# A change to a kernel

A Trainium2 kernel in raw Bass. Each change is traced through the code before it is run; then its result is given, and at the end why.

## The inputs

The reference program's inputs, by name, type and shape:

~~~text
L0_attn_x: float32 [4, 1024, 1024]
L0_attn_Wq: float32 [1024, 1024]
L0_attn_Wk: float32 [256, 1024]
L0_attn_Wv: float32 [256, 1024]
L0_attn_Wo: float32 [1024, 1024]
L0_ffn_in_gamma: float32 [1024]
L0_ffn_in_beta: float32 [1024]
L0_ffn_agg_w: float32 [1024, 1024]
L0_ffn_agg_b: float32 [1024]
L0_ffn_pn_gamma: float32 [1024]
L0_ffn_pn_beta: float32 [1024]
L0_ffn_d1_w: float32 [1024, 4096]
L0_ffn_d1_b: float32 [4096]
L0_ffn_d2_w: float32 [4096, 1024]
L0_ffn_d2_b: float32 [1024]
L0_ffn_bc_w: float32 [1024, 1024]
L0_ffn_bc_b: float32 [1024]
L0_ffn_gate_w: float32 [1024, 1024]
L0_ffn_gate_b: float32 [1024]
L0_ffn_out_gamma: float32 [1024]
L0_ffn_out_beta: float32 [1024]
~~~

## The kernel

This version passes the check below. Parts that the changes do not touch are left out, as marked.

~~~python
from contextlib import ExitStack
import concourse.bass as bass
from concourse import mybir
F32 = mybir.dt.float32
F32R = mybir.dt.float32r
ACT = mybir.ActivationFunctionType
ALU = mybir.AluOpType
AX = mybir.AxisListType
P = 128
B, T, C = 4, 1024, 1024
HEADS, KV, HS = 16, 4, 64
WINDOW, SINK = 512, 4
HID = 4096
KB = C // P
TB = T // P
HB = HID // P
BANK = 512
WB = WINDOW // P
WIDE = (WB + 1) * P
NEG = -3.0e38
SCALE = HS ** -0.5
# ... lines 22 to 26 left out
GROUP = HEADS // KV
UNITS = KV * TB
PT_SLOTS = 8
# ... lines 30 to 37 left out
def blocks_of(qb):
    return min(qb + 1, WB + 1)
# ... lines 40 to 44 left out
def ln_statistics(dve, ln, n, src, rows, st, mv):
    for half in range(2):
        last = dve.bn_stats(st[0:rows, half, :], src[:, half * BANK:(half + 1) * BANK])
# ... lines 48 to 57 left out
def ln_apply(dve, ln, n, dst, src, mv, rstd, rows):
    dve.wait_ge(ln.rstd_done, n + 1)
    return dve.tensor_scalar(dst, src, mv[0:rows, 0:1], rstd[0:rows, 0:1], ALU.subtract, ALU.mult)
def prepare_weights(nc, WT, Wq, Wk, Wv):
    SLOTS = 4
    with ExitStack() as ctx:
        def sb(name, shape, dt):
            return ctx.enter_context(nc.sbuf_tensor(name, shape, dt))
        def sem(name):
            return ctx.enter_context(nc.semaphore(name))
        raw = [sb(f"w_raw{s}", [P, C], F32) for s in range(SLOTS)]
        split = [sb(f"w_split{s}", [P, 2, C], F32R) for s in range(SLOTS)]
        ident = sb("w_ident", [P, P], F32)
        turned = [ctx.enter_context(nc.psum_tensor(f"w_turned{s}", [P, C], F32)) for s in range(SLOTS)]
# ... lines 72 to 79 left out
        with nc.Block() as block:
            @block.sync
            def _(sp):
# ... lines 83 to 89 left out
            def _(pool):
                pool.memset(ident[:, :], 0.0).then_inc(zeroed, 1)
                pool.wait_ge(zeroed, 1)
                pool.affine_select(out=ident[:, :], in_=ident[:, :], compare_op=ALU.not_equal, fill=1.0,
                                   base=0, pattern=[[-1, P]], channel_multiplier=1).then_inc(ident_ready, 1)
            @block.tensor
            def _(pe):
                pe.wait_ge(ident_ready, 1)
                for t in range(O0):
# ... lines 99 to 102 left out
                    for c in range(KB):
                        last = pe.transpose(turned[s][:, bass.ts(c, P)], raw[s][:, bass.ts(c, P)], ident[:, :])
                    last.then_inc(transposed, 1)
            @block.scalar
            def _(act):
                for t in range(SLOTS):
                    act.dma_start(raw[t][:, :], source(t)).then_inc(raw_loaded[t], 16)
                for t in range(O0):
# ... lines 111 to 114 left out
                    act.activation(split[s][:, 0, :], turned[s][:, :], ACT.Copy).then_inc(hi_ready, 1)
# ... lines 116 to 118 left out
            def _(dve):
                for t in range(O0):
                    s = t % SLOTS
                    dve.wait_ge(hi_ready, t + 1)
                    dve.tensor_tensor(split[s][:, 1, :], turned[s][:, :], split[s][:, 0, :].bitcast(F32),
                                      ALU.subtract).then_inc(lo_ready, 1)
def unit_of(s):
    return s // TB, s % TB
def has_sink(qb):
    return qb > WB
def turns_of(qb):
    return blocks_of(qb) + has_sink(qb)
def turns_before(u):
    b, s = divmod(u, UNITS)
    whole = sum(turns_of(qb) for qb in range(TB))
    return (KV * b + s // TB) * whole + sum(turns_of(qb) for qb in range(s % TB))
def blocks_before(u):
    b, s = divmod(u, UNITS)
    whole = sum(blocks_of(qb) for qb in range(TB))
    return (KV * b + s // TB) * whole + sum(blocks_of(qb) for qb in range(s % TB))
def unit_with_block(m):
    whole = sum(blocks_of(qb) for qb in range(TB))
    u, left = TB * (m // whole), m % whole
    while left >= blocks_of(u % TB):
        left -= blocks_of(u % TB)
        u += 1
    return u
def attend(nc, WT, Y, BC, x, in_gamma, in_beta, agg_w, agg_b, pn_gamma, pn_beta, d1_w, d1_b, d2_w, d2_b,
           bc_w, bc_b):
    with ExitStack() as ctx:
        def sb(name, shape, dt=F32):
            return ctx.enter_context(nc.sbuf_tensor(name, shape, dt))
        def ps(name, cols):
            return ctx.enter_context(nc.psum_tensor(name, [P, cols], F32))
# ... lines 153 to 158 stand in the diff
        k_hi = sb("k_hi", [P, KV, TB, P + SINK], F32R)
        k_lo = sb("k_lo", [P, KV, TB, P + SINK], F32R)
        v = sb("v", [P, TB, KV, HS])
        q = sb("q", [P, GROUP, T], F32R)
        q_hi, q_lo = q[:, 0:GROUP // 2, :], q[:, GROUP // 2:GROUP, :]
        kw = q[:, :, :].rearrange("p h t -> p (h t)").rearrange("p (m n) -> p m n", m=K_TILES)
        probs = sb("probs", [P, 2 * GROUP, WIDTH])
        probs_flat = probs[:, :, :].rearrange("p h n -> p (h n)")
        xn = [probs_flat[:, C * t:C * t + C] for t in range(2)]
        pt = sb("pt", [P, PT_SLOTS, GROUP, P])
        mask = sb("mask", [P, WIDTH])
        mask4 = sb("mask4", [P, WIDE])
        y = [sb(f"y{n}", [P, 2 * P]) for n in range(2)]
        neg_max, row_sum, inv_sum = (sb(n, [P, 2 * GROUP]) for n in ("neg_max", "row_sum", "inv_sum"))
        ident = sb("ident", [P, P])
        fold = sb("fold", [P, 2, B])
        st = [sb(f"st{s}", [P, 2, 6]) for s in range(2)]
        mv = [sb(f"mv{s}", [P, 2]) for s in range(2)]
        rstd = [sb(f"rstd{s}", [P, 2]) for s in range(2)]
        eps_x, eps_ffn, minus_half = sb("eps_x", [P, 1]), sb("eps_ffn", [P, 1]), sb("minus_half", [P, 1])
        fw = [sb(f"fw{s}", [P, 4 * BANK]) for s in range(2)]
        rows = sb("rows", [P, BANK])
        small_rows = sb("small_rows", [P, C + KV * HS])
# ... lines 182 to 190 stand in the diff
        h_pre = sb("h_pre", [P, HB, B])
        cols = sb("cols", [P, HB * B + COLS - B])
        cols_view = cols[:, 0:HB * B].rearrange("p (k b) -> p k b", b=B)
        s_ps = [ps(f"s_ps{n}", 2 * BANK) for n in range(2)]
        t_ps = [ps(f"t_ps{n}", BANK) for n in range(2)]
        o_ps, j_ps = ps("o_ps", BANK), ps("j_ps", BANK)
# ... lines 197 to 202 left out
        kw_loaded = sem("kw_loaded")
        fw_loaded = [sem(f"fw_loaded{s}") for s in range(2)]
        y_stored = [sem(f"y_stored{n}") for n in range(2)]
        bc_stored = sem("bc_stored")
        filled, masks_ready, ident_ready, fold_ready = (sem("filled"), sem("masks_ready"), sem("ident_ready"),
                                                        sem("fold_ready"))
# ... lines 209 to 215 stand in the diff
        inv_ready, normed = sem("inv_ready"), sem("normed")
        turned, pt_ready, pv_done, y_ready = sem("turned"), sem("pt_ready"), sem("pv_done"), sem("y_ready")
        fw_used, rows_ready, f_turned = sem("fw_used"), sem("rows_ready"), sem("f_turned")
        summed = sem("summed")
        t_rows_ready, cols_ready = sem("t_rows_ready"), sem("cols_ready")
        hid_turned, hid_ready, gelu_done = sem("hid_turned"), sem("hid_ready"), sem("gelu_done")
# ... lines 222 to 242 left out
        for s in range(2 * TB + 2, UNITS):
            TILES_AT[s] = [s]
        HIDDEN_AT = {TB: 0, 2 * TB: 1}
        SUMS = 2 * TB + UNITS - 2 * TB - 1
# ... lines 247 to 250 left out
        def piece_at(s):
            half, part = divmod(s, 4)
            piece = 2 * half + 2 + part // 2
            return (piece, *FILL[part]) if piece < 4 * KV else None
# ... lines 255 to 257 left out
        def piece_bank(piece):
            return t_ps[1] if piece == 1 else j_ps
        Q_LNS, LNS = 2, TB + 1
        with nc.Block() as block:
            @block.sync
            def _(sp):
                def fw_load(n):
# ... lines 265 to 269 left out
                    dst = fw[n % 2][:, :].rearrange("p (two n) -> p two n", two=2) if two else fw[n % 2][:, :]
                    sp.dma_start(dst, fw_source(n)).then_inc(fw_loaded[n % 2], 16)
# ... lines 272 to 278 left out
                def store_y(b, s):
                    g, qb = unit_of(s)
                    u = UNITS * b + s
                    sp.wait_ge(y_ready, u + 1)
                    sp.dma_start(Y[TB * b + qb, :, 2 * g:2 * g + 2, :],
# ... lines 284 to 300 left out
                for b in range(B):
# ... lines 302 to 305 left out
                    for s in range(UNITS + 2):
                        if 1 <= s < UNITS + 1:
                            for _ in TILES_AT[s - 1]:
                                fw_load(n)
                                n += 1
                        if s % TB in (2, 4) and s < UNITS:
                            g, slot = s // TB, s % TB // 2 - 1
                            sp.wait_ge(q_full, 4 * KV * b + 4 * g + 2 + slot + 1)
                            if g + 1 < KV:
# ... lines 315 to 317 left out
                        if s == UNITS and b + 1 < B:
                            sp.wait_ge(scores_ready, GROUP * UNITS * (b + 1))
# ... lines 320 to 330 left out
                for n in range(2):
                    sp.wait_ge(y_stored[n], 16 * B * UNITS // 2)
            @block.gpsimd
            def _(pool):
                pool.memset(small_rows[:, :], 0.0).then_inc(rows_zeroed, 1)
                pool.memset(ident[:, :], 0.0)
# ... lines 337 to 343 left out
                pool.affine_select(out=ident[:, :], in_=ident[:, :], compare_op=ALU.not_equal, fill=1.0,
                                   base=0, pattern=[[-1, P]], channel_multiplier=1).then_inc(ident_ready, 1)
                for m in (mask, mask4):
                    pool.affine_select(out=m[:, 0:P], in_=m[:, 0:P], compare_op=ALU.is_ge, fill=NEG,
                                       base=-1, pattern=[[1, P]], channel_multiplier=-1)
                    pool.affine_select(out=m[:, WB * P:WIDE], in_=m[:, WB * P:WIDE], compare_op=ALU.is_ge, fill=NEG,
# ... lines 350 to 355 stand in the diff
                    for t in range(TB):
                        if t >= 2:
                            pool.wait_ge(x_turned, TB * b + t - 1)
                        elif b:
                            pool.wait_ge(turned, turns_before(UNITS * b - 1))
                        pool.dma_start(xn[t % 2], x[b, bass.ts(t, P), :]).then_inc(x_loaded[t % 2], 16)
                        if t >= 1:
                            ln_rstd(pool, ln, Q_LNS + LNS * b + t - 1, mv[(t - 1) % 2], rstd[(t - 1) % 2], P, eps_x,
                                    minus_half)
                    ln_rstd(pool, ln, Q_LNS + LNS * b + TB - 1, mv[(TB - 1) % 2], rstd[(TB - 1) % 2], P, eps_x,
                            minus_half)
                    ln_rstd(pool, ln, Q_LNS + LNS * b + TB, mv[0], rstd[0], B, eps_ffn, minus_half)
                    pool.wait_ge(v_ready, TB * b + 1)
# ... lines 369 to 376 stand in the diff
                            last = pool.tensor_copy(k[:, :, block_no, P:P + SINK], k[:, :, 0, 0:SINK])
                    last.then_inc(k_sink_ready, 1)
            @block.scalar
            def _(act):
                def copy_rows(tiles):
                    act.wait_ge(fw_used, tiles)
                    act.activation(rows[:, :], f_ps[:, :], ACT.Copy).then_inc(rows_ready, 1)
                def x_high(b, t):
                    act.wait_ge(x_turned, TB * b + t + 1)
                    act.activation(x_hi[:, :, bass.ts(t, P)], s_ps[t % 2][:, :].rearrange("p (k n) -> p k n", n=P),
                                   ACT.Copy).then_inc(x_hi_ready, 1)
                def v_copy(b, t):
                    act.wait_ge(v_full, TB * b + t + 1)
                    act.activation(v[:, t, :, :], t_ps[0][:, 0:KV * HS].rearrange("p (g d) -> p g d", d=HS),
                                   ACT.Copy).then_inc(v_ready, 1)
                def k_copies(b, n):
                    m, ch = n % 2, n // 2
                    act.wait_ge(k_full, 4 * b + n + 1)
                    for head in range(2):
                        for half in range(2):
                            last = act.activation(k_hi[HS * half:HS * half + HS, 2 * m + head, 4 * ch:4 * ch + 4, 0:P],
                                                  (j_ps, t_ps[1])[m][HS * head:HS * head + HS, :]
                                                  .rearrange("p (k n) -> p k n", n=P), ACT.Copy)
                    last.then_inc(k_hi_ready, 1)
                def q_copies(b, piece):
                    pair, ch = piece % 2, piece // 2 % 2
                    act.wait_ge(q_full, 4 * KV * b + piece + 1)
                    act.activation(q_hi[:, pair, bass.ts(ch, BANK)], piece_bank(piece)[:, :], ACT.Copy
                                   ).then_inc(q_hi_ready, 1)
                def take_turned(b, s, i):
                    _, qb = unit_of(s)
# ... lines 408 to 423 stand in the diff
                    width = blocks_of(qb) * P + (SINK if has_sink(qb) else 0)
                    slot = GROUP * (u % 2) + head
                    act.wait_ge(masked, GROUP * u + head + 1)
                    act.activation(probs[:, slot, 0:width], probs[:, slot, 0:width], ACT.Exp,
# ... lines 428 to 434 stand in the diff
                    for i in range(6):
                        if i < n:
                            take_turned(b, s - 1, i)
                        if i in (1, 2, 4, 5) and s < UNITS:
                            exponentials(b, s, i - 1 - (i > 3))
                    if piece_end(s) is not None and s < UNITS:
                        q_copies(b, piece_end(s))
                for b in range(B):
# ... lines 443 to 449 left out
                            k_copies(b, 1)
                            if b == 0:
                                copy_rows(AGG_TILES)
                    k_copies(b, 2)
                    k_copies(b, 3)
                    q_copies(b, 0)
# ... lines 456 to 462 stand in the diff
                copy_rows(FW_ALL)
            @block.tensor
            def _(pe):
                pe.wait_ge(ident_ready, 1)
                pe.wait_ge(fold_ready, 1)
                def turn_rows(n):
                    pe.wait_ge(t_rows_ready, n + 1)
                    for k in range(KB):
                        last = pe.matmul(f_cols[:, B * k:B * k + B], small_rows[0:64, bass.ts(k, P)],
                                         ident[0:64, COLS:COLS + B], start=True, stop=True)
                    last.then_inc(f_turned, 1)
                def ffn_tile(n, first, start, stop):
                    pe.wait_ge(fw_loaded[n % 2], 16 * (n // 2) + 16)
                    for j in range(4):
                        last = pe.matmul(f_ps[COLS * j:COLS * j + COLS, :], cols[:, B * first[j]:B * first[j] + COLS],
                                         fw[n % 2][:, bass.ts(j, BANK)], start=start, stop=stop)
# ... lines 479 to 481 left out
                def fold_rows(n):
                    pe.wait_ge(rows_ready, n + 1)
                    if 0 < n < 1 + 3 * B:
                        pe.wait_ge(y_ready, UNITS * (n // 3))
# ... lines 486 to 488 left out
                def turn(b, t):
# ... lines 490 to 492 left out
                    elif b:
                        pe.wait_ge(masked, GROUP * UNITS * b)
                    for c in range(KB):
                        last = pe.transpose(s_ps[t % 2][:, bass.ts(c, P)], xn[t % 2][:, bass.ts(c, P)], ident[:, :])
                    last.then_inc(x_turned, 1)
                def v_proj(b, t):
                    pe.wait_ge(x_lo_ready, TB * b + t + 1)
                    if t == 0:
                        pe.wait_ge(vw_loaded, 32 * b + 32)
                        if b:
                            pe.wait_ge(pt_ready, turns_before(UNITS * b))
                    else:
                        pe.wait_ge(v_ready, TB * b + t)
                    for c in range(KB):
                        for xs, wp in ((x_hi, 0), (x_hi, 1), (x_lo, 0)):
                            last = pe.matmul(t_ps[0][:, 0:KV * HS], xs[:, c, bass.ts(t, P)],
                                             w[:, :, wp * C + c * P:wp * C + c * P + P],
                                             start=(c == 0 and xs is x_hi and wp == 0), stop=(c == KB - 1 and xs is x_lo))
                    last.then_inc(v_full, 1)
                def proj(out, weights, ch, a, z):
                    for i in range(a, z):
                        c, m = divmod(i, 3)
                        wp, xs = ((0, x_hi), (0, x_lo), (1, x_hi))[m]
                        last = pe.matmul(out[:, :], weights[:, wp * C + c * P:wp * C + c * P + P],
                                         xs[:, c, bass.ts(ch, BANK)], start=i == 0, stop=i == STEPS - 1)
                    return last
                def k_proj(b, n):
                    m, ch = n % 2, n // 2
                    if n == 0:
                        pe.wait_ge(kw_loaded, 32 * b + 32)
                        if b:
                            pe.wait_ge(y_ready, UNITS * b)
# ... lines 525 to 528 left out
                    proj((j_ps, t_ps[1])[m], kw[:, m, :], ch, 0, STEPS).then_inc(k_full, 1)
                def q_proj(b, piece, a, z):
                    g, ch, pair = piece // 4, piece // 2 % 2, piece % 2
                    if a == 0:
                        if ch == 0:
                            pe.wait_ge(w_loaded[pair], 16 * (KV * b + g) + 16)
                        if piece < 2:
                            pe.wait_ge(k_lo_ready, 4 * b + 3 + piece)
                        else:
                            pe.wait_ge(q_lo_ready, 4 * KV * b + piece)
# ... lines 539 to 541 left out
                def scores(b, s, pair):
                    g, qb = unit_of(s)
                    u = UNITS * b + s
                    n = blocks_of(qb)
                    if s % 4 == 0:
                        pe.wait_ge(q_lo_ready, 4 * KV * b + 2 * (s // 4) + pair + 1)
                    if s == 0 and pair == 0:
                        pe.wait_ge(k_lo_ready, 4 * b + 4)
                    if s == WB + 1 and pair == 0:
                        pe.wait_ge(k_sink_ready, b + 1)
                    if s or pair:
                        pe.wait_ge(masked, GROUP * u + 2 * pair)
                    first = qb - n + 1
                    pieces = [(0, slice(first, first + min(n, WB)), P)]
                    if n > WB:
                        pieces.append((BANK, slice(qb, qb + 1), P + (SINK if has_sink(qb) else 0)))
                    for o, blocks, keys in pieces:
                        width = (blocks.stop - blocks.start) * keys
                        for m, (qs, k) in enumerate(((q_hi, k_hi), (q_hi, k_lo), (q_lo, k_hi))):
                            for head in range(2):
                                h = slice(HS * head, HS * head + HS)
                                last = pe.matmul(s_ps[head][:, o:o + width], qs[h, pair, bass.ts(qb, P)],
                                                 k[h, g, blocks, 0:keys], start=m == 0, stop=m == 2)
                    last.then_inc(scores_ready, 2)
                def turn_probs(b, s, i):
                    _, qb = unit_of(s)
                    u = UNITS * b + s
                    if i == 0:
                        pe.wait_ge(normed, GROUP * u + GROUP)
                    if turns_before(u) + i >= 2:
# ... lines 572 to 581 stand in the diff
                    u = UNITS * b + s
                    n = blocks_of(qb)
                    if s == 0:
                        pe.wait_ge(v_ready, TB * b + TB)
                    if u:
                        pe.wait_ge(y_ready, u)
                    pe.wait_ge(summed, sums_before(b, min(s + 2, UNITS)))
# ... lines 589 to 595 stand in the diff
                            lhs, rhs = v[:, qb - n + 1 + i, g, :], pt[:, (blocks_before(u) + i) % PT_SLOTS, :, :]
                        else:
                            lhs, rhs = v_sink[:, g, :], pt_sink[u % 2]
                        for half in range(2):
                            last = pe.matmul(o_ps[HS * half:HS * half + HS, 0:2 * P], lhs, rhs[:, half::2, :],
                                             start=i == 0, stop=i == turns_of(qb) - 1)
                    last.then_inc(pv_done, 1)
                def turn_hidden(b, s, half):
                    pe.wait_ge(rows_ready, 1 + 3 * b + half + 1)
                    pe.wait_ge(y_ready, UNITS * b + s - 1)
                    spread = ident[:, :].rearrange("p (j n) -> p j n", n=COLS)[:, :, 0:B]
                    for i in range(4):
                        last = pe.matmul(f_ps[:, 4 * B * i:4 * B * i + 4 * B], rows[:, bass.ts(i, P)], spread,
                                         start=True, stop=True)
                    last.then_inc(hid_turned, 1)
                def ffn_step(b, s):
                    if UNITS * b + s > 1:
                        pe.wait_ge(y_ready, UNITS * b + s - 1)
# ... lines 614 to 628 left out
                def step(b, s):
                    turns = turns_of(unit_of(s - 1)[1]) if s else 0
                    fill = piece_at(s)
                    a, z = fill[1:] if fill else (0, 0)
                    early = a > 0
                    for i in range(max(turns, GROUP)):
# ... lines 635 to 642 left out
                        if a < z and (early or i >= 2):
                            more = min(z, a + (3 if early else 2))
                            q_proj(b, fill[0], a, more)
                            a = more
                    if a < z:
                        q_proj(b, fill[0], a, z)
# ... lines 649 to 651 left out
                for b in range(B):
# ... lines 653 to 671 left out
                    for s in range(UNITS):
                        step(b, s)
                    for i in range(6):
                        turn_probs(b, UNITS - 1, i)
                        if i < 2 and b + 1 < B:
                            turn(b + 1, i)
                    values(b, UNITS - 1)
# ... lines 679 to 685 left out
            def _(dve):
                dve.wait_ge(ident_ready, 1)
                for ch in range(2):
                    last = dve.tensor_reduce(
                        fold[:, ch, :], ident[:, :].rearrange("p (k c n) -> p c n k", k=2, c=2)[:, ch, 0:B, :], AX.X, ALU.add)
                last.then_inc(fold_ready, 1)
                def scale_cols(gamma, n):
                    dve.wait_ge(f_turned, n + 1)
                    for k in range(KB):
                        last = dve.tensor_scalar(cols_view[:, k, :], f_cols[:, B * k:B * k + B],
                                                 affine[:, gamma, k:k + 1], affine[:, gamma + 1, k:k + 1],
                                                 ALU.mult, ALU.add)
                    last.then_inc(cols_ready, 1)
                def add_rows(n, dst, carry):
                    dve.wait_ge(folded, n + 1)
                    for ch in range(2):
                        part = bass.ts(ch, BANK)
                        out = dst[:, part] if carry is None else rows[COLS * ch:COLS * ch + B, :]
# ... lines 704 to 706 left out
                    if carry is not None:
                        last.then_inc(biased, 1)
                        dve.wait_ge(biased, n)
                        for ch in range(2):
                            part = bass.ts(ch, BANK)
                            dve.tensor_tensor(dst[:, part], carry[:, part], rows[COLS * ch:COLS * ch + B, :],
# ... lines 713 to 719 left out
                def x_low(b, t):
                    dve.wait_ge(x_hi_ready, TB * b + t + 1)
                    dve.tensor_tensor(x_lo[:, :, bass.ts(t, P)], s_ps[t % 2][:, :].rearrange("p (k n) -> p k n", n=P),
                                      x_hi[:, :, bass.ts(t, P)].bitcast(F32), ALU.subtract).then_inc(x_lo_ready, 1)
                def k_low(b, n):
                    m, ch = n % 2, n // 2
                    dve.wait_ge(k_hi_ready, 4 * b + n + 1)
                    for head in range(2):
                        h = slice(HS * head, HS * head + HS)
                        for half in range(2):
                            last = dve.tensor_tensor(
                                k_lo[HS * half:HS * half + HS, 2 * m + head, 4 * ch:4 * ch + 4, 0:P],
                                (j_ps, t_ps[1])[m][h, :].rearrange("p (k n) -> p k n", n=P),
                                k_hi[h, 2 * m + head, 4 * ch:4 * ch + 4, 0:P].bitcast(F32), ALU.subtract)
                    last.then_inc(k_lo_ready, 1)
                def q_low(b, piece):
                    pair, ch = piece % 2, piece // 2 % 2
                    dve.wait_ge(q_hi_ready, 4 * KV * b + piece + 1)
                    dve.tensor_tensor(q_lo[:, pair, bass.ts(ch, BANK)], piece_bank(piece)[:, :],
                                      q_hi[:, pair, bass.ts(ch, BANK)].bitcast(F32), ALU.subtract
                                      ).then_inc(q_lo_ready, 1)
                def mask_scores(b, s, head):
                    _, qb = unit_of(s)
                    u = UNITS * b + s
                    n = blocks_of(qb) * P
                    width = n + (SINK if has_sink(qb) else 0)
                    m = mask4[:, 0:n] if qb == WB else mask[:, WIDE - n:WIDE - n + width]
                    slot = GROUP * (u % 2) + head
                    if u == 0 and head == 0:
                        dve.wait_ge(masks_ready, 3)
                    dve.wait_ge(scores_ready, GROUP * u + head + 1)
                    dve.tensor_tensor_reduce(out=probs[:, slot, 0:width], in0=s_ps[head % 2][:, 0:width], in1=m,
                                             scale=-SCALE, scalar=-NEG, op0=ALU.add, op1=ALU.min,
                                             accum_out=neg_max[:, slot:slot + 1]).then_inc(masked, 1)
                def invert(b, s, pair):
                    u = UNITS * b + s
                    part = slice(GROUP * (u % 2) + 2 * pair, GROUP * (u % 2) + 2 * pair + 2)
                    dve.wait_ge(exp_done, GROUP * u + 2 * pair + 2)
                    dve.reciprocal(inv_sum[:, part], row_sum[:, part]).then_inc(inv_ready, 1)
                def divide(b, s, head):
                    _, qb = unit_of(s)
                    u = UNITS * b + s
                    width = blocks_of(qb) * P + (SINK if has_sink(qb) else 0)
                    slot = GROUP * (u % 2) + head
                    if head % 2 == 0:
                        dve.wait_ge(inv_ready, 2 * u + head // 2 + 1)
                    dve.tensor_scalar(probs[:, slot, 0:width], probs[:, slot, 0:width], inv_sum[:, slot:slot + 1], None,
                                      ALU.mult).then_inc(normed, 1)
                def take_y(b, s):
                    u = UNITS * b + s
                    dve.wait_ge(pv_done, u + 1)
# ... lines 771 to 776 stand in the diff
                    if b == 0 and half == 0:
                        dve.wait_ge(bias_spread, 1)
                    dve.tensor_tensor(h_pre[:, n:n + 16, :].rearrange("p (j i) r -> p j i r", i=4),
                                      f_ps[:, 0:16 * B].rearrange("p (i j r) -> p j i r", j=4, r=B),
                                      d1_bias_rows[:, n:n + 16, :].rearrange("p (j i) r -> p j i r", i=4),
                                      ALU.add).then_inc(hid_ready, 1)
                def add_sums(b, s):
# ... lines 784 to 801 left out
                def step(b, s):
# ... lines 803 to 806 left out
                    if s in HIDDEN_AT:
                        add_hidden(b, HIDDEN_AT[s])
                    invert(b, s, 0)
                    divide(b, s, 0)
                    divide(b, s, 1)
                    if TILES_AT[s]:
                        add_sums(b, s)
# ... lines 814 to 819 stand in the diff
                        q_low(b, piece_end(s))
                dve.wait_ge(last_loaded, 16)
                ln_statistics(dve, ln, 0, thought, B, st[0], mv[0])
                ln_apply(dve, ln, 0, thought, thought, mv[0], rstd[0], B).then_inc(last_normed, 1)
                dve.wait_ge(last_normed, 1)
                ln_statistics(dve, ln, 1, thought, B, st[1], mv[1])
                ln_apply(dve, ln, 1, t_rows, thought, mv[1], rstd[1], B).then_inc(t_rows_ready, 1)
# ... lines 827 to 833 left out
                for b in range(B):
# ... lines 835 to 856 left out
                    q_low(b, 1)
                    for s in range(UNITS):
                        step(b, s)
                    take_y(b, UNITS - 2)
                    if b + 1 < B:
                        stats(b + 1, 0)
# ... lines 863 to 868 stand in the diff
                    add_rows(1 + b, thought, thought)
                dve.wait_ge(thought_ready, 2 + 2 * B)
                dve.tensor_copy(t_rows, thought).then_inc(t_rows_ready, 1)
                dve.wait_ge(f_turned, 2 + B)
                dve.tensor_copy(cols_view[:, 0:KB, :], f_cols.rearrange("p (k b) -> p k b", b=B)).then_inc(cols_ready, 1)
                dve.wait_ge(bias_loaded, 48)
                add_rows(1 + B, t_rows, None)
def finish(nc, Wo, Y, BC, x, gate_w, gate_b, out_gamma, out_beta, out):
    TILES = B * TB
    with ExitStack() as ctx:
        def sb(name, shape, dt=F32):
            return ctx.enter_context(nc.sbuf_tensor(name, shape, dt))
        def ps(name):
            return ctx.enter_context(nc.psum_tensor(name, [P, C], F32))
        def sem(name):
            return ctx.enter_context(nc.semaphore(name))
        wo = sb("wo", [P, O_TILES, 2, KB, P], F32R)
        g_hi, g_lo = sb("g_hi", [P, KB, C], F32R), sb("g_lo", [P, KB, C], F32R)
        gate_bias, gamma, beta, bc = (sb(n, [P, C]) for n in ("gate_bias", "gamma", "beta", "bc"))
        xt = [sb(f"b_x{s}", [P, C]) for s in range(2)]
        xn = [sb(f"b_xn{s}", [P, C]) for s in range(2)]
        yt = [sb(f"b_y{s}", [P, C]) for s in range(2)]
        x_hi, x_lo = ([sb(f"{n}{s}", [P, KB, P], F32R) for s in range(2)] for n in ("bx_hi", "bx_lo"))
        y_hi, y_lo = sb("by_hi", [P, KB, P], F32R), sb("by_lo", [P, KB, P], F32R)
        a, res = sb("b_a", [P, C]), sb("b_res", [P, C])
        ident = sb("b_ident", [P, P])
# ... lines 895 to 900 left out
        RAW = len(raw)
# ... lines 902 to 911 left out
        xn_ready, turned = sem("b_xn_ready"), sem("b_turned")
# ... lines 913 to 915 left out
        normed, scaled, shifted, sig2_ready = sem("b_normed"), sem("b_scaled"), sem("b_shifted"), sem("b_sig2")
# ... lines 917 to 928 left out
        GROUP = TB // 2
        def tiles(eng, body, start=None):
            with eng.Fori(0, TILES // GROUP - 1) as i:
                if start:
                    start(i)
                for s in range(GROUP):
                    body(GROUP * i + s, s % 2, 2 * i + s // 2, i if s == 0 else None)
            if start:
                start(TILES // GROUP - 1)
            for s in range(GROUP):
                body(TILES - GROUP + s, s % 2, (TILES - GROUP + s) // 2, TILES // GROUP - 1 if s == 0 else None)
        def follows(t, n):
            return not isinstance(t, int) or t + n < TILES
        with nc.Block() as block:
            @block.sync
            def _(sp):
                start_counted(sp, stored, dma=True)
                for s in range(2):
                    sp.dma_start(xt[s][:, :], x_flat[bass.ts(s, P), :]).then_inc(x_loaded[s], 16)
                sp.dma_start(yt[0][:, :], y_rows[0:P, :]).then_inc(y_loaded[0], 16)
                for n in range(WEIGHTS):
                    if n >= RAW:
                        sp.wait_ge(w_lo_ready, n - RAW + 1)
                    src = (gate_w, Wo)[n % 2]
                    sp.dma_start(raw[n % RAW][:, :], src[bass.ts(n // 2, P), :]).then_inc(raw_loaded[n % RAW], 16)
                sp.wait_ge(w_lo_ready, WEIGHTS)
                sp.dma_start(yt[1][:, :], y_rows[bass.ts(1, P), :]).then_inc(y_loaded[1], 16)
                for dst, vec in ((gate_bias, gate_b), (gamma, out_gamma), (beta, out_beta)):
                    sp.dma_start(dst[:, :], vec.partition_broadcast(P)).then_inc(vec_loaded, 16)
                def load_bc(group):
                    if not isinstance(group, int) or group:
                        sp.wait_ge(mixed, after(GROUP * group))
                    sp.dma_start(bc[:, :], bc_rows[bass.ds(group, 1), :].rearrange("a c -> (a c)")
                                 .partition_broadcast(P)).then_inc(bc_loaded, 16)
                def body(t, s, pair, group):
                    if follows(t, 2):
                        sp.wait_ge(y_lo_ready, after(t + 1))
                        sp.dma_start(yt[s][:, :], y_rows[bass.ds(P * (t + 2), P), :]).then_inc(y_loaded[s], 16)
                    sp.wait_ge(res_ready, after(t + 1))
                    if follows(t, 2):
                        sp.dma_start(xt[s][:, :], x_flat[bass.ds(P * (t + 2), P), :]).then_inc(x_loaded[s], 16)
                    sp.dma_start(out_flat[bass.ts(t, P), :], res[:, :]).then_inc(stored, 16)
# ... lines 971 to 973 left out
            def _(pool):
                pool.memset(ident[:, :], 0.0)
# ... lines 976 to 979 left out
                pool.affine_select(out=ident[:, :], in_=ident[:, :], compare_op=ALU.not_equal, fill=1.0,
                                   base=0, pattern=[[-1, P]], channel_multiplier=1).then_inc(ident_ready, 1)
# ... lines 982 to 988 left out
            def _(act):
                for n in range(WEIGHTS):
                    if n % 2 == 0:
                        act.wait_ge(raw_loaded[n % RAW], 16 * (n // RAW) + 16)
                        act.activation(g_hi[:, n // 2, :], raw[n % RAW][:, :], ACT.Copy).then_inc(w_hi_ready, 1)
                    else:
                        act.wait_ge(wo_turned, n // 2 + 1)
                        act.activation(wo_flat(n // 2, 0), wo_ps(n // 2)[:, :], ACT.Copy).then_inc(w_hi_ready, 1)
                def hi_part(dst, src, ready):
                    act.activation(dst[:, :, :].rearrange("p k n -> p (k n)"), src[:, :], ACT.Copy).then_inc(ready, 1)
                act.wait_ge(turned, 1)
# ... lines 1000 to 1002 left out
                def body(t, s, pair, group):
                    act.wait_ge(z_ready, t + 1)
                    act.activation(a[:, :], a[:, :], ACT.Sigmoid).then_inc(sig_ready, 1)
                    if follows(t, 1):
                        act.wait_ge(turned, t + 2)
# ... lines 1008 to 1017 left out
            def _(pe):
                pe.wait_ge(ident_ready, 1)
                def turn(t, s):
                    pe.wait_ge(xn_ready, t + 1)
                    for c in range(KB):
                        last = pe.transpose(x_ps[:, bass.ts(c, P)], xn[s][:, bass.ts(c, P)], ident[:, :])
                    last.then_inc(turned, 1)
                def products(out_, hi, lo, w_hi, w_lo, blocks=range(KB)):
                    for c in blocks:
                        for lhs, rhs in ((hi, w_hi), (hi, w_lo), (lo, w_hi)):
                            for half in range(2):
                                last = pe.matmul(out_[:, bass.ts(half, BANK)], lhs[:, c, :], rhs(c, half),
# ... lines 1030 to 1032 left out
                def gate_part(part):
                    return lambda c, half: part[:, c, bass.ts(half, BANK)]
# ... lines 1035 to 1037 left out
                for n in range(O_TILES):
# ... lines 1039 to 1042 left out
                    for c in range(KB):
                        last = pe.transpose(wo_ps(n)[:, bass.ts(c, P)], raw[i % RAW][:, bass.ts(c, P)], ident[:, :])
# ... lines 1045 to 1058 left out
            def _(dve):
# ... lines 1060 to 1065 left out
                for n in range(WEIGHTS):
                    dve.wait_ge(w_hi_ready, n + 1)
                    if n % 2 == 0:
                        dst, src, hi = g_lo[:, n // 2, :], raw[n % RAW][:, :], g_hi[:, n // 2, :]
                    else:
                        dst, src, hi = wo_flat(n // 2, 1), wo_ps(n // 2)[:, :], wo_flat(n // 2, 0)
                    dve.tensor_tensor(dst, src, hi.bitcast(F32), ALU.subtract).then_inc(w_lo_ready, 1)
                def lo_part(dst, src, hi, hi_ready, n, ready):
                    dve.wait_ge(hi_ready, n)
                    dve.tensor_tensor(dst[:, :, :].rearrange("p k n -> p (k n)"), src[:, :],
# ... lines 1076 to 1080 left out
                def body(t, s, pair, group):
# ... lines 1082 to 1091 left out
                    dve.tensor_tensor(a[:, :], a[:, :], bc[:, :], ALU.mult).then_inc(mixed, 1)
# ... lines 1093 to 1100 left out
                    ln_apply(dve, ln, n, a[:, :], a[:, :], mv[s], rstd[s], P).then_inc(normed, 1)
                    dve.wait_ge(normed, t + 1)
                    dve.tensor_tensor(a[:, :], a[:, :], gamma[:, :], ALU.mult).then_inc(scaled, 1)
# ... lines 1104 to 1106 left out
                    dve.tensor_tensor(a[:, :], a[:, :], res[:, :], ALU.mult).then_inc(silu_done, 1)
                    dve.wait_ge(silu_done, t + 1)
                    dve.wait_ge(out_done, t + 1)
                    dve.tensor_tensor(a[:, :], out_ps[:, :], a[:, :], ALU.mult).then_inc(gated, 1)
# ... lines 1111 to 1115 left out
def program(nc, x, Wq, Wk, Wv, Wo, in_gamma, in_beta, agg_w, agg_b, pn_gamma, pn_beta, d1_w, d1_b, d2_w, d2_b,
            bc_w, bc_b, gate_w, gate_b, out_gamma, out_beta, out):
    WT = nc.dram_tensor("WT", (O0, P, 2 * C), F32, kind="Internal").ap()
    Y = nc.dram_tensor("Y", (B * TB, P, KB, P), F32, kind="Internal").ap()
    BC = nc.dram_tensor("BC", (B, 2, C), F32, kind="Internal").ap()
# ... lines 1121 to 1145 left out
    got = tuple(r.results[0][f"out_{i}_dram"] for i in range(len(_OUTS)))
    return got[0]
~~~

## The check

Each version is built for the chip and then run in the instruction-level simulator with its race detector on. The run must end, and the outputs must be finite and agree with the reference within bounds. A version can fail by a data race, a semaphore race, a deadlock, NaN or inf, wrong values, a read of memory that it has not written, or a refusal by the build. The simulator fills memory that was never written with NaN and refuses most reads of bytes that still belong to an earlier tile. The race detector takes semaphore waits and drains, with what follows from them, as order. Queue order serves between TensorE's matmuls and transposes, except in the row-tile case below; on another engine it does not order a compute instruction's write after an earlier compute instruction's read, whatever the distance. It also counts as data races, when nothing orders them, two engines on one PSUM bank and 32-partition quadrant, reads included; two matmuls from different row tiles of one tiling mode into one bank and quadrant; and two Pool instructions in which different Q7 cores both read or both write the same 16 partitions, the cores being counted from each operand's start partition. A wait on an engine's compute instruction covers its earlier compute instructions. Most reads of SBUF or PSUM bytes last written under another tensor's name are refused, padding included.

## Change 1, to the kernel above

~~~diff
--- before.py
+++ after.py
@@ -153,6 +153,7 @@
         def sem(name):
             return ctx.enter_context(nc.semaphore(name))
         WIDTH = WIDE + SINK
+        SINKS = GROUP * SINK
         x_hi = sb("x_hi", [P, KB, T], F32R)
         x_lo = sb("x_lo", [P, KB, T], F32R)
         w = sb("w", [P, 2, 2 * C], F32R)
@@ -182,9 +183,10 @@
         thought = small_rows[0:B, 0:C]
         t_rows = small_rows[COLS:COLS + B, 0:C]
         bias_rows = small_rows[64:64 + B, 0:C]
-        pt_sink = [small_rows[96:96 + SINK, BANK * n:BANK * n + BANK].rearrange("p (h q) -> p h q", h=GROUP)
+        pt_sink = [small_rows[96:96 + SINKS, BANK * n:BANK * n + BANK].rearrange("p (h q) -> p h q", h=GROUP)
                    for n in range(2)]
-        v_sink = small_rows[96:96 + SINK, C:C + KV * HS].rearrange("p (g d) -> p g d", d=HS)
+        v_sink = small_rows[96:96 + SINKS, C:C + KV * HS].rearrange("p (g d) -> p g d", d=HS)
+        own_head = sb("own_head", [SINKS, GROUP])
         affine = sb("affine", [P, 4, KB])
         d1_bias = sb("d1_bias", [P, HB])
         d1_bias_rows = sb("d1_bias_rows", [P, HB, B])
@@ -209,7 +211,7 @@
         ln = LayerNormStats(sem("ln_stats"), sem("ln_var"), sem("ln_rstd"), sem("ln_eps"), sem("ln_wait_over"))
         xn_ready, x_turned, x_hi_ready, x_lo_ready = sem("xn_ready"), sem("x_turned"), sem("x_hi_r"), sem("x_lo_r")
         k_full, k_hi_ready, k_lo_ready = sem("k_full"), sem("k_hi_r"), sem("k_lo_r")
-        k_sink_ready, v_sink_ready = sem("k_sink_r"), sem("v_sink_r")
+        k_sink_ready, v_sink_ready, own_ready = sem("k_sink_r"), sem("v_sink_r"), sem("own_ready")
         v_full, v_ready = sem("v_full"), sem("v_ready")
         q_full, q_hi_ready, q_lo_ready = sem("q_full"), sem("q_hi_r"), sem("q_lo_r")
         scores_ready, masked, exp_done = sem("scores_ready"), sem("masked"), sem("exp_done")
@@ -350,6 +352,14 @@
                                        base=0, pattern=[[-1, P]], channel_multiplier=1).then_inc(masks_ready, 1)
                 pool.wait_ge(masks_ready, 2)
                 pool.memset(mask4[:, 0:SINK], 0.0).then_inc(masks_ready, 1)
+                pool.memset(own_head[:, :], 1.0).then_inc(own_ready, 1)
+                pool.wait_ge(own_ready, 1)
+                pool.affine_select(out=own_head[:, :], in_=own_head[:, :], compare_op=ALU.is_ge, fill=0.0,
+                                   base=0, pattern=[[-SINK, GROUP]], channel_multiplier=1).then_inc(own_ready, 1)
+                pool.wait_ge(own_ready, 2)
+                pool.affine_select(out=own_head[:, :], in_=own_head[:, :], compare_op=ALU.is_ge, fill=0.0,
+                                   base=SINK - 1, pattern=[[SINK, GROUP]], channel_multiplier=-1
+                                   ).then_inc(own_ready, 1)
                 ln_rstd(pool, ln, 0, mv[0], rstd[0], B, eps_x, minus_half)
                 ln_rstd(pool, ln, 1, mv[1], rstd[1], B, eps_ffn, minus_half)
                 for b in range(B):
@@ -369,8 +379,10 @@
                     pool.wait_ge(ln.rstd_done, Q_LNS + LNS * b + TB + 1)
                     if b:
                         pool.wait_ge(k_sink_ready, b)
-                    pool.tensor_copy(v_sink, v[0:SINK, 0, :, :]).then_inc(v_sink_ready, 1)
-                    pool.wait_ge(v_sink_ready, b + 1)
+                    for head in range(GROUP):
+                        pool.dma_start(v_sink[SINK * head:SINK * head + SINK, :, :], v[0:SINK, 0, :, :]
+                                       ).then_inc(v_sink_ready, 16)
+                    pool.wait_ge(v_sink_ready, 16 * GROUP * (b + 1))
                     pool.wait_ge(k_lo_ready, 4 * b + 2)
                     for k in (k_hi, k_lo):
                         for block_no in range(WB + 1, TB):
@@ -408,16 +420,11 @@
                     u = UNITS * b + s
                     bank = t_ps[(turns_before(u) + i) % 2]
                     act.wait_ge(turned, turns_before(u) + i + 1)
-                    if i < blocks_of(qb):
-                        m = blocks_before(u) + i
-                        if m >= PT_SLOTS:
-                            act.wait_ge(pv_done, unit_with_block(m - PT_SLOTS) + 1)
-                        dst, src = pt[:, m % PT_SLOTS, :, :], bank[:, :]
-                    else:
-                        if u >= 2:
-                            act.wait_ge(pv_done, u - 1)
-                        dst, src = pt_sink[u % 2], bank[0:SINK, :]
-                    act.activation(dst, src.rearrange("p (h q) -> p h q", q=P), ACT.Copy).then_inc(pt_ready, 1)
+                    m = blocks_before(u) + i
+                    if m >= PT_SLOTS:
+                        act.wait_ge(pv_done, unit_with_block(m - PT_SLOTS) + 1)
+                    act.activation(pt[:, m % PT_SLOTS, :, :], bank[:, :].rearrange("p (h q) -> p h q", q=P), ACT.Copy
+                                   ).then_inc(pt_ready, 1)
                 def exponentials(b, s, head):
                     _, qb = unit_of(s)
                     u = UNITS * b + s
@@ -428,7 +435,7 @@
                                    bias=neg_max[:, slot:slot + 1], scale=-1.0,
                                    accum_out=row_sum[:, slot:slot + 1]).then_inc(exp_done, 1)
                 def step(b, s):
-                    n = turns_of(unit_of(s - 1)[1]) if s else 0
+                    n = blocks_of(unit_of(s - 1)[1]) if s else 0
                     if s == 2 * TB + 1:
                         act.wait_ge(hid_ready, 2 * b + 2)
                         act.activation(cols_view, h_pre[:, :, :], ACT.Gelu).then_inc(gelu_done, 1)
@@ -456,7 +463,7 @@
                     q_copies(b, 1)
                     for s in range(UNITS):
                         step(b, s)
-                    for i in range(6):
+                    for i in range(WB + 1):
                         take_turned(b, UNITS - 1, i)
                         if i < 2 and b + 1 < B:
                             x_high(b + 1, i)
@@ -572,10 +579,14 @@
                         pe.wait_ge(pt_ready, turns_before(u) + i - 1)
                     if s == 0 and i == 0:
                         pe.wait_ge(v_ready, TB * b + TB)
-                    rows_ = P if i < blocks_of(qb) else SINK
+                    if i == blocks_of(qb):
+                        pe.transpose(t_ps[(turns_before(u) + i) % 2][0:SINKS, 0:P],
+                                     probs[:, GROUP * (u % 2):GROUP * (u % 2) + GROUP, P * i:P * i + SINK],
+                                     ident[:, :]).then_inc(turned, 1)
+                        return
                     for head in range(GROUP):
-                        last = pe.transpose(t_ps[(turns_before(u) + i) % 2][0:rows_, bass.ts(head, P)],
-                                            probs[:, GROUP * (u % 2) + head, P * i:P * i + rows_], ident[:, :])
+                        last = pe.transpose(t_ps[(turns_before(u) + i) % 2][:, bass.ts(head, P)],
+                                            probs[:, GROUP * (u % 2) + head, P * i:P * i + P], ident[:, :])
                     last.then_inc(turned, 1)
                 def values(b, s):
                     g, qb = unit_of(s)
@@ -589,7 +600,7 @@
                     if s + 1 in HIDDEN_AT:
                         pe.wait_ge(hid_ready, 2 * b + HIDDEN_AT[s + 1] + 1)
                     if s == WB + 1:
-                        pe.wait_ge(v_sink_ready, b + 1)
+                        pe.wait_ge(v_sink_ready, 16 * GROUP * (b + 1))
                     for i in range(turns_of(qb)):
                         pe.wait_ge(pt_ready, turns_before(u) + i + 1)
                         if i < n:
@@ -771,6 +782,19 @@
                     if u >= 2:
                         dve.wait_ge(y_stored[u % 2], 16 * (u // 2))
                     dve.tensor_copy(y[u % 2][:, :], o_ps[:, 0:2 * P]).then_inc(y_ready, 1)
+                def take_sinks(b, s):
+                    _, qb = unit_of(s)
+                    u = UNITS * b + s
+                    n = turns_before(u) + blocks_of(qb)
+                    if u == WB + 1:
+                        dve.wait_ge(own_ready, 3)
+                    dve.wait_ge(turned, n + 1)
+                    if u >= 2:
+                        dve.wait_ge(pv_done, u - 1)
+                    dve.tensor_tensor(pt_sink[u % 2],
+                                      t_ps[n % 2][0:SINKS, 0:P].unsqueeze(1).to_broadcast([SINKS, GROUP, P]),
+                                      own_head[:, :].unsqueeze(2).to_broadcast([SINKS, GROUP, P]),
+                                      ALU.mult).then_inc(pt_ready, 1)
                 def add_hidden(b, half):
                     n = 16 * half
                     dve.wait_ge(hid_turned, 2 * b + half + 1)
@@ -814,6 +838,8 @@
                     mask_scores(b, s, 2)
                     mask_scores(b, s, 3)
                     invert(b, s, 1)
+                    if s and has_sink(unit_of(s - 1)[1]):
+                        take_sinks(b, s - 1)
                     divide(b, s, 2)
                     divide(b, s, 3)
                     if piece_end(s) is not None:
@@ -863,6 +889,7 @@
                         normalise(b + 1, 0)
                         stats(b + 1, 1)
                         normalise(b + 1, 1)
+                    take_sinks(b, UNITS - 1)
                     take_y(b, UNITS - 1)
                     if b == 0:
                         dve.wait_ge(bias_loaded, 32)
~~~

### Trace

**Step 1. Hunks in order.**
- `SINKS = GROUP * SINK` = 16.
- `pt_sink` and `v_sink` grow from partitions 96:100 to 96:112 of `small_rows`; new SBUF tensor `own_head` [16, 4].
- New semaphore `own_ready`.
- Pool builds `own_head` by a memset and two `affine_select`.
- `v_sink` is filled by four DMAs, +16 each, instead of one Pool copy; the wait becomes 64(b+1).
- ACT `take_turned` loses the sink branch; ACT `step` and the batch tail loop over blocks only.
- PE `turn_probs` turns the sinks of four heads in one transpose to `t_ps[..][0:16, 0:128]`.
- PE `values` waits `v_sink_ready` 64(b+1).
- New DVE `take_sinks` reads `t_ps` and `own_head`, writes `pt_sink`, increments `pt_ready`. It is called in `step` after `invert(b, s, 1)`, and in the tail before `take_y(b, UNITS - 1)`.

**Step 2. Is the new arithmetic right?** The transpose input is `probs[:, 4 heads, 640:644]` at i = 5, sixteen columns in the order 4h + k, so output partition 4h + k holds head h, sink k. The first select keeps p - 4h >= 0 and the second keeps 3 + 4h - p >= 0, so `own_head[p, h]` is 1 exactly for p in 4h..4h+3. The product puts zeros in the other heads' columns. `v_sink[4h + k]` is `v[k]`, so contracting over 16 rows gives each head its own four terms. Values agree.

**Step 3. Are the operands legal?** DVE reads one PSUM operand and one SBUF operand, which respects the one-PSUM-input rule of the Trainium skill's PSUM page. Its output is fp32 in SBUF at partition 96. The matmul operands both start at 96 and cover 16 partitions. The DMAs are SBUF to SBUF, with partitions in dim 0 and equal dtypes. `own_head` is written whole by the memset, and each Pool step waits the previous one. DVE waits `own_ready` 3 at u = 5, its first use. Nothing fails here.

**Step 4. Four DMAs on one semaphore.** Intermediate values could be met by a mix, but the waits are for 64, 128, 192 and 256, each the full sum of everything issued. Pool issues the next batch's group only after its own wait. Their source is covered by `pool.wait_ge(v_ready, TB * b + 1)`. The old readers of `v_sink` are PE matmuls of batch b-1, earlier on PE than the `v_full` behind that `v_ready`. Closed by that wait.

**Step 5. Does `take_sinks` in `step` deadlock?** In step s it needs `exp_done` 4u + 4 and `turned` n + 1. The exponentials need scores of unit s; `values(b, s - 1)` needs the sink increment. The exact placement of `scores` and `values` inside PE `step` is left out. The tail, with turns of unit 31 followed by `values(b, UNITS - 1)` and DVE `take_y(b, UNITS - 2)` after the loop, fits `values(s - 1)` closing step s. PE turn 5 waits only for `pt_ready` T + 4, which needs ACT's copies 0 to 3. No cycle is visible in the printed lines.

**Step 6. `pt_ready` now has two incrementing engines: are they ordered inside `step`?** Let T = `turns_before(u)` of a five-block sink unit. ACT adds counts T+1 to T+5, and DVE should add T+6. PE's turn 5 waits `pt_ready` T + 4 only, so `turned` T + 6 does not imply that ACT's copy 4 is complete. In `step`, however, `invert(b, s, 1)` comes first and waits `exp_done` for head 3 of unit s. On ACT head 3 runs at i = 5 (5 - 1 - 1), after `take_turned(b, s - 1, 4)`. A wait on an ACT instruction covers its earlier ones, so the DVE increment follows all five ACT increments. In the other direction, ACT's copy 0 of unit s follows a turn that waits `normed` 4u + 4; `divide(b, s, 3)` sits after `take_sinks` on DVE. Middle units are ordered both ways.

**Step 7. The same question for the tail, unit 31 of batch 0.** One group of 8 blocks has 30 block turns and 3 sink turns, 33 in all. `turns_before(31)` = 99 + 25 + 2 = 126. The turns are therefore 126 to 131, and the sink is turn 131.
- PE turn i = 5: `pe.wait_ge(pt_ready, turns_before(u) + i - 1)` waits 130, which is ACT's copies 0 to 3 (127..130). It then raises `turned` to 132.
- ACT copy i = 4: waits `turned` 131, copies to `pt` slot (115 + 4) % 8 = 7, and increments `pt_ready`.
- DVE `take_sinks(0, 31)`: waits `turned` 132 and `pv_done` 30, then increments `pt_ready`.

There is no `invert` of a following unit here. What precedes on DVE is `take_y(b, UNITS - 2)`, which waits `pv_done` 31, the values of unit 30, and then the statistics and normalisation of the next batch's first x tiles. Their printed inputs come from Pool, whose x load waits `turned` 126. None of these names ACT's copy 4 of unit 31. In batch 3 the `if b + 1 < B` block is skipped altogether, so only `take_y(b, UNITS - 2)` stands before `take_sinks`.

So at `pt_ready` = 130 two increments are in flight with no order: ACT's copy of turn 130 and DVE's product for turn 131. PE `values(0, 31)` at i = 4 does `pe.wait_ge(pt_ready, turns_before(u) + i + 1)`, a wait for 131. Either increment meets it. If DVE's comes first, PE reads `pt` slot 7 before ACT has written it.

**Step 8. Could another printed line close that?** ACT's copy 4 may also wait `pv_done` for `unit_with_block(111)`, which delays ACT, not DVE. `values` has the waits `y_ready` 31 and `summed`; neither depends on copy 4 of unit 31. Two banks are used (130 % 2 = 0, 131 % 2 = 1), so there is no bank conflict to force an order. The question stays open for all four batches.

**Step 9. Remaining places.** PE reuse of the sink's bank waits for `pt_ready` including the DVE count. `v_proj` waits `turns_before(UNITS * b)`, the full total. The x loads cover `probs_flat` 0:2048, and unit 31's slots 4..7 start at 2576, so the late sink transpose reads untouched bytes. `pt_sink` reuse waits `pv_done` u - 1, meaning unit u - 2 is finished.

**Step 10. Weighing.** Arithmetic, operands and the middle units hold. The tail call lacks the order that `invert(b, s, 1)` gives in `step`: the wait for `pt_ready` 131 can be met by ACT's or by DVE's increment. This holds on every schedule as a missing order. The unordered read of `pt` slot 7 is its consequence. The forecast is a semaphore race report on `pt_ready` at the last unit of batch 0, with a data race as the nearest alternative label.

Verdict before the run: it fails with a semaphore race (chance of passing: 8 in 100).

### Result

The version was refused by the build.

~~~text
AssertionError: matmul: the stationary operand (lhsT) lowers to [[5152, 128], [644, 4], [1, 4]], which must be a [K, M] pattern with exactly one free dimension (got 3 dims including the partition dim); slice or rearrange lhsT so its free dims merge (the compiler back end: "RHS AP can only have one free dimension")
  line 471, in attend: @block.tensor
  line 684, in _: step(b, s)
  line 647, in step: turn_probs(b, s - 1, i)
  line 583, in turn_probs: pe.transpose(t_ps[(turns_before(u) + i) % 2][0:SINKS, 0:P],
~~~

## Trying a fix

The build refuses the transpose's stationary operand. In [[5152, 128], [644, 4], [1, 4]] the pair 5152 is a partition row of `probs` (8 slots of 644 columns), 644 is the step between heads, and 1 by 4 are the sinks. Four columns cannot merge with a step of 644, so two free dimensions remain where one is allowed. The change's `probs[:, GROUP * (u % 2):GROUP * (u % 2) + GROUP, P * i:P * i + SINK]` brings this about. A repair can put a unit's 16 sink values side by side while keeping one transpose. `divide` already passes over them, so it can write them packed. Behind this, step 7's missing order holds: `take_sinks` also needs ACT's block copies done before its increment of `pt_ready`.

~~~diff
--- before.py
+++ after.py
@@ -188,4 +188,5 @@
         v_sink = small_rows[96:96 + SINKS, C:C + KV * HS].rearrange("p (g d) -> p g d", d=HS)
         own_head = sb("own_head", [SINKS, GROUP])
+        sink_probs = sb("sink_probs", [P, 2 * SINKS])
         affine = sb("affine", [P, 4, KB])
         d1_bias = sb("d1_bias", [P, HB])
@@ -582,5 +583,5 @@
                     if i == blocks_of(qb):
                         pe.transpose(t_ps[(turns_before(u) + i) % 2][0:SINKS, 0:P],
-                                     probs[:, GROUP * (u % 2):GROUP * (u % 2) + GROUP, P * i:P * i + SINK],
+                                     sink_probs[:, SINKS * (u % 2):SINKS * (u % 2) + SINKS],
                                      ident[:, :]).then_inc(turned, 1)
                         return
@@ -771,8 +772,12 @@
                     _, qb = unit_of(s)
                     u = UNITS * b + s
-                    width = blocks_of(qb) * P + (SINK if has_sink(qb) else 0)
+                    width = blocks_of(qb) * P
                     slot = GROUP * (u % 2) + head
                     if head % 2 == 0:
                         dve.wait_ge(inv_ready, 2 * u + head // 2 + 1)
+                    if has_sink(qb):
+                        dve.tensor_scalar(sink_probs[:, SINK * slot:SINK * slot + SINK],
+                                          probs[:, slot, width:width + SINK], inv_sum[:, slot:slot + 1], None,
+                                          ALU.mult)
                     dve.tensor_scalar(probs[:, slot, 0:width], probs[:, slot, 0:width], inv_sum[:, slot:slot + 1], None,
                                       ALU.mult).then_inc(normed, 1)
@@ -790,4 +795,5 @@
                         dve.wait_ge(own_ready, 3)
                     dve.wait_ge(turned, n + 1)
+                    dve.wait_ge(pt_ready, n)
                     if u >= 2:
                         dve.wait_ge(pv_done, u - 1)
~~~

The operand becomes 16 adjacent columns. Each packed write precedes the `normed` increment of its head, which PE waits for; a half is rewritten at least two units later, after `take_sinks` waited for its transpose. The wait for `pt_ready` n puts ACT's five increments before DVE's, the tail included. The new tensor takes 128 bytes per partition, which likely fits. The broadcast views in `take_sinks`, not reached before the refusal, and the left-out lines are the remaining risk. Chance of passing: 80 in 100.

The patched version passed the check.

The run confirms that sixteen adjacent columns are accepted as the stationary operand, and that the broadcast views and the new tensor build; the patched version was not run on a chip. The patch cures the refusal and keeps one transpose. It adds four small DVE writes per sink unit and, in the tail, keeps the product in `take_sinks` from running beside ACT's last block copy. No run tested `dve.wait_ge(pt_ready, n)` alone, so its need rests on step 7's reading of the code and not on a run.

## Why change 1 failed

The deciding rule comes from the builder's message: a stationary operand is a [K, M] pattern with exactly one free dimension. Two free dims, each with a count above 1, merge only when the outer step equals the inner count times the inner step, which the head step of `probs` does not. Before the change, each transpose took `probs[:, GROUP * (u % 2) + head, ...]`. The integer head index removed the head dim and left a single run of columns.

On a chip. The build refuses this version, so no program exists and nothing reaches a chip.

The trace in hindsight. Step 2 took the slice as "sixteen columns in the order 4h + k" and did not write down its strides. Step 3 asked whether operands are legal but visited the DVE operands, the DMAs and the `values` matmuls, leaving out the new transpose. Its "Nothing fails here", and Step 10's claim that the operands hold, were therefore false. `WIDTH = WIDE + SINK` and `SINK` were printed, and the replaced line took one head at a time.

The second fault, two engines incrementing `pt_ready` in the tail of unit 31, was not reached by the run of change 1, and no run tested it alone. Step 7's counts recheck: 99 + 27 = 126, slot 119 % 8 = 7, and a wait for 131 that either increment can meet. The patched version does not have it, because `take_sinks` waits for `pt_ready` n before it adds its own count. Step 10 nevertheless ranked it first, though a build refusal precedes any simulated race.

To carry over. When a change gives a transpose or a matmul a new slice as its stationary operand, for example by merging several per-slot transposes into one, write out that operand's [step, count] list and check that its free dims merge into one, before tracing any semaphore.
